# A change to a kernel

A Trainium2 kernel in raw Bass. Each change is traced through the code before it is run; then its result is given, and at the end why.

## The inputs

From the reference program:

~~~python
kernel_name = 'mk_vit_tower_postln_d2_tok_img768_r4_590d81'
~~~

The reference program's inputs, by name, type and shape:

~~~text
x: float32 [32, 96, 96, 3]
L0_tok_W_proj: float32 [768, 192]
L0_tok_b_proj: float32 [192]
L0_tok_cls_token: float32 [1, 1, 192]
L0_tok_pos_embedding: float32 [37, 192]
L0_attn_U_Q: float32 [96, 192]
L0_attn_V_Q: float32 [192, 96]
L0_attn_U_K: float32 [96, 192]
L0_attn_V_K: float32 [192, 96]
L0_attn_U_V: float32 [96, 192]
L0_attn_V_V: float32 [192, 96]
L0_attn_bias_q: float32 [192]
L0_attn_bias_k: float32 [192]
L0_attn_bias_v: float32 [192]
L0_attn_M_U: float32 [16, 64]
L0_attn_M_V: float32 [64, 16]
L0_ffn_slots: float32 [64, 192]
L0_ffn_scale: float32 [64]
L0_ffn_fc1_weight: float32 [64, 192, 768]
L0_ffn_fc1_bias: float32 [64, 768]
L0_ffn_fc2_weight: float32 [64, 768, 192]
L0_ffn_fc2_bias: float32 [64, 192]
L0_ffn_norm_weight: float32 [192]
L1_attn_Wq: float32 [192, 384]
L1_attn_Wk: float32 [192, 384]
L1_attn_Wv: float32 [192, 192]
L1_attn_lambda_p: float32 [12, 1, 1]
L1_attn_Wo: float32 [192, 192]
L1_attn_bo: float32 [192]
L1_ffn_P: float32 [8, 192, 16]
L1_ffn_C: float32 [8, 64, 16]
L1_ffn_W1: float32 [8, 64, 16, 32]
L1_ffn_b1: float32 [8, 64, 32]
L1_ffn_W2: float32 [8, 64, 32, 16]
L1_ffn_b2: float32 [8, 64, 16]
L1_ffn_G1: float32 [128, 64]
L1_ffn_g1b: float32 [64]
L1_ffn_G2: float32 [64, 192]
L1_ffn_g2b: float32 [192]
~~~

## The kernel

This version passes the check below. Parts that the changes do not touch are left out, as marked.

~~~python
from contextlib import ExitStack
import concourse.bass as bass
from concourse import mybir
B, T, D = 32, 37, 192
NPATCH = T - 1
PD = 768
PC = PD // 128
NH, HD = 12, 16
HH = NH // 2
FH = D // 2
R0 = 96
RM = 64
SLOTS = 64
HID = 768
HC = HID // 128
PAIRS = B // 2
QP = 4
QB = 2 * QP
QUADS = PAIRS // QP
QT = QB * T
ROWS = 64 + T
GS = 4
GROUPS = SLOTS // GS
TOK = B * T
SEG, SR, SM, SH, SK, SG = 8, 16, 64, 32, 4, 64
CH = SM * SH // 128
TC = 396
TP = 3 * TC
TT = 10
TZ = TT * 128
PARTS = 3
ZR = 6 * SR + PARTS
EPS = 1e-5
TINY = 1e-10
LOW = -3.0e38
WORK = 12310
def tower(nc, io):
    f32 = mybir.dt.float32
    bf16 = mybir.dt.bfloat16
    ALU = mybir.AluOpType
    ACT = mybir.ActivationFunctionType
    AX = mybir.AxisListType.X
    ds = bass.ds
    def spread(ap, axis, n):
        ap = ap.unsqueeze(axis)
        shape = list(ap.shape)
        shape[axis] = n
        return ap.to_broadcast(shape)
    def nth(step, per, n):
        return step * per + n
    def settle(eng, s, value):
        eng.wait_ge(s, value)
        eng.sem_inc(s_settled, 1)
    with ExitStack() as ctx:
        def sb(name, shape, dt=f32):
            return ctx.enter_context(nc.sbuf_tensor(name, shape, dt))
        def sem(name):
            return ctx.enter_context(nc.semaphore(name))
        def dram(name, shape, dt):
            return nc.dram_tensor(name, shape, dt, kind="Internal").ap()
        TALL, SHORT = GS * HID, GS * HID // 2
        FC2 = HC * GS * D
        KH, ZW = 2 * QB * HH * T, SEG * TP // 2
# ... lines 64 to 67 left out
        def tenant(home, rows, at, shape, dt=f32):
            n = 1
            for x in shape:
                n *= x
            words = n // (2 if dt == bf16 else 1)
            ap = home[0:rows, at:at + words]
            if dt != f32:
                ap = ap.bitcast(dt)
            names = "abcde"[:len(shape)]
            kw = {c: x for c, x in zip(names, shape)}
            return ap.rearrange(f"p ({' '.join(names)}) -> p {' '.join(names)}", **kw)
        class Tenants:
            def __init__(self, home, at=0):
                self.home, self.at = home, at
            def __call__(self, shape, dt=f32):
                ap = tenant(self.home, shape[0], self.at, shape[1:], dt)
                n = 1
                for x in shape[1:]:
                    n *= x
                self.at += n // (2 if dt == bf16 else 1)
                assert self.at <= self.home.shape[1], (self.at, self.home.shape)
                return ap
# ... lines 90 to 99 left out
        k_heads1 = tenant(stream, FH, 0, [2, 2, QB, HH, T])
        w1s = tenant(stream, ZR, W1_AT, [SEG, SM * SH], bf16)
        late = Tenants(stream, KH * 2)
        w_q1 = late([FH, 2, 2 * D])
# ... lines 104 to 106 left out
        gate_parts = tenant(stream, 128, 0, [PARTS, 4, TZ], bf16)
        zs = tenant(stream, ZR, PARTS * 4 * TZ // 2, [SEG, TP], bf16)
        ws = tenant(early, PARTS * 32, 0, [2 * SEG, TP], bf16)
        ident = sb("ident", [128, 128])
# ... lines 111 to 148 left out
        work = sb("work", [128, WORK])
# ... lines 150 to 158 left out
        mv = w([128, QP, 2])
        rstd = w([128, QP])
        var_e = w([128, QP])
        h_out = w([128, QP, D])
# ... lines 163 to 166 left out
        H_STRIDE = T
# ... lines 168 to 219 left out
        P = ctx.enter_context(nc.psum_tensor("P", [128, 8, 512], f32))
# ... lines 221 to 236 left out
        NORM = "resid stats mv var rstd h_out"
        TURN = "h_turned h_t"
        ATTENTION = ("q_made k_made v_made q_ready k_ready_a k_ready_v v_ready scores row_max shifted probs "
                     "probs_turned probs_t mixed sums normed")
        def layer_sems(p, *names):
            return {n: sem(f"{p}_{n}") for n in " ".join(names).split()}
        L0 = layer_sems("l0", TURN, ATTENTION, NORM)
# ... lines 244 to 264 left out
        SMALL_LOADS = [
# ... lines 266 to 269 left out
        SMALL = 16 * len(SMALL_LOADS)
        def pe_turn(pe, L, it, src, ready, per, past=0):
            for j in range(QP):
                pe.wait_ge(ready, nth(it, per, past * per + j + 1))
                for kc in range(2):
                    at = ((j % 2) * 2 + kc) * 128
                    mm = pe.transpose(P[0:FH, 4 + j // 2, at:at + ROWS],
                                      src[0:ROWS, j, kc * FH:(kc + 1) * FH], ident[0:ROWS, 0:ROWS])
                if j % 2:
                    mm.then_inc(L["h_turned"], 1)
        def take_turned(eng, copy, L, it, g, dst):
            eng.wait_ge(L["h_turned"], nth(it, 2, g + 1))
            src = P[0:FH, 4 + g, :].rearrange("p (j k e r) -> p j k e r", j=2, k=2, e=2)
            for j in range(2):
                copy(dst[:, :, 4 * g + 2 * j:4 * g + 2 * j + 2, :], src[:, j, :, :, 0:T]).then_inc(L["h_t"], 1)
        def pe_qk(pe, L, it, which, w_q, w_k):
            pe.wait_ge(L["h_t"], nth(it, QP, QP))
            for m in which:
                for w, at, made in ((w_q, 4 * m, "q_made"), (w_k, 4 * m + 2, "k_made")):
                    for mc in range(2):
                        for kc in range(2):
                            mm = pe.matmul(P[0:FH, at + mc, 0:QT], w[:, kc, m * D + mc * FH:m * D + (mc + 1) * FH],
                                           h_t[:, kc, :, :], start=(kc == 0), stop=(kc == 1))
                        mm.then_inc(L[made], 1)
        def v_bank(maps):
            return 6 if maps == 1 else 2
        def pe_v(pe, L, it, maps, w_v):
            if maps == 2:
                pe.wait_ge(L["k_ready_a"], nth(it, HH * maps, HH))
                pe.wait_ge(L["k_ready_v"], nth(it, HH * maps, HH))
            for b in range(QB):
                for e in range(2):
                    for kc in range(2):
                        mm = pe.matmul(P[64 * e:64 * e + T, v_bank(maps) + b // 4, (b % 4) * FH:(b % 4 + 1) * FH],
                                       h_t[:, kc, b, :], w_v[:, kc, e * FH:(e + 1) * FH],
                                       start=(kc == 0), stop=(kc == 1), skip_group_check=True)
                if b % 4 == 3:
                    mm.then_inc(L["v_made"], 1)
# ... lines 308 to 322 left out
        def pe_turn_probs(pe, L, it, maps, u):
            pe.wait_ge(L["probs"], nth(it, QP * maps, u + 1))
            if u == 0 and maps == 1:
                pe.wait_ge(L["v_ready"], nth(it, 4, 4))
            for hp in range(HH):
                mm = pe.transpose(P[:, 4 + 2 * (u % 2) + hp // 3, (hp % 3) * ROWS:(hp % 3 + 1) * ROWS],
                                  probs[0:ROWS, u % 2, hp, :, :].rearrange("p a k -> p (a k)"), ident[0:ROWS, 0:ROWS])
            mm.then_inc(L["probs_turned"], 1)
        def pe_mix(pe, L, it, maps, u):
# ... lines 332 to 335 left out
            if u >= 2:
                pe.wait_ge(L["normed"], nth(it, QP * maps, u - 1))
            for e in range(2):
                for hp in range(HH):
# ... lines 340 to 344 left out
        def pe_attention(pe, L, it, maps, k_heads, after_first=None, before_turn=None, beside_mix=None):
            U = QP * maps
# ... lines 347 to 359 left out
        def act_q(act, L, it, maps, which, bias, k_heads):
            for m in which:
                for mc in range(2):
                    act.wait_ge(L["q_made"], nth(it, 2 * maps, 2 * m + mc + 1))
                    act.activation(q_t[:, m, mc, :], P[0:FH, 4 * m + mc, 0:QT], ACT.Identity,
                                   bias=0.0 if bias is None else bias[:, mc:mc + 1]).then_inc(L["q_ready"], 1)
                act.wait_ge(L["k_made"], nth(it, 2 * maps, 2 * m + 1))
                for h in range(HH):
                    act.activation(k_heads[:, m, 0, :, h, :], P[0:FH, 4 * m + 2, 0:QT].rearrange("p (b t) -> p b t", t=T),
                                   ACT.Identity, scale=hmask[:, h:h + 1],
                                   bias=0.0 if bias is None else bias_km[:, 0, h:h + 1]).then_inc(L["k_ready_a"], 1)
        def dve_k(dve, L, it, maps, which, bias, k_heads):
            for m in which:
                dve.wait_ge(L["k_made"], nth(it, 2 * maps, 2 * m + 2))
                for h in range(HH):
                    src = P[0:FH, 4 * m + 3, 0:QT].rearrange("p (b t) -> p b t", t=T)
                    if bias is None:
                        ins = dve.tensor_scalar(k_heads[:, m, 1, :, h, :], src, hmask[:, h:h + 1], None, ALU.mult)
                    else:
                        ins = dve.tensor_scalar(k_heads[:, m, 1, :, h, :], src, hmask[:, h:h + 1],
                                                bias_km[:, 1, h:h + 1], ALU.mult, ALU.add)
                    ins.then_inc(L["k_ready_v"], 1)
# ... lines 382 to 394 left out
        def dve_softmax(dve, L, it, maps, u):
            src = P[0:ROWS, u % 2, 0:NH * T].rearrange("p (h k) -> p h k", k=T)
            dve.wait_ge(L["scores"], nth(it, QP * maps, u + 1))
            dve.tensor_reduce(row_max[0:ROWS, u % 2, :], src, AX, ALU.max).then_inc(L["row_max"], 1)
            dve.wait_ge(L["row_max"], nth(it, QP * maps, u + 1))
            if u >= 2:
                dve.wait_ge(L["probs"], nth(it, QP * maps, u - 1))
            dve.tensor_tensor(shifted[0:ROWS, u % 2, :, :], src, spread(row_max[0:ROWS, u % 2, :], 2, T),
                              ALU.subtract).then_inc(L["shifted"], 1)
        def act_exp(act, L, it, maps, u):
            act.wait_ge(L["shifted"], nth(it, QP * maps, u + 1))
            act.activation(probs[0:ROWS, u % 2, :, :, 0:T].rearrange("p a b k -> p (a b) k"), shifted[0:ROWS, u % 2, :, :],
                           ACT.Exp, scale=HD ** -0.5).then_inc(L["probs"], 1)
        def act_probs_t(act, L, it, maps, u):
            act.wait_ge(L["probs_turned"], nth(it, QP * maps, u + 1))
            if u >= 2:
                act.wait_ge(L["mixed"], nth(it, QP * maps, u - 1))
            act.activation(probs_t[:, u % 2, :, :].rearrange("p (g h) t -> p g (h t)", g=2),
                           P[:, 4 + 2 * (u % 2):6 + 2 * (u % 2), 0:3 * ROWS], ACT.Copy).then_inc(L["probs_t"], 1)
        def act_attention(act, L, it, maps, after_first=None):
            U = QP * maps
            for k in range(U + 1):
                if k < U:
                    act_exp(act, L, it, maps, k)
                if k == 0 and after_first:
                    after_first()
                if k >= 1:
                    act_probs_t(act, L, it, maps, k - 1)
        def dve_norm(dve, L, it, maps, u):
            j, m = u // maps, u % maps
            U = QP * maps
# ... lines 426 to 438 left out
            out = out.rearrange("p (h d) -> p h d", d=HD)
            dve.tensor_tensor(out, o[:, :, 0:HD], spread(by, 2, HD), ALU.mult).then_inc(L["normed"], 1)
            if m:
                dve.wait_ge(L["normed"], nth(it, U, u + 1))
                dve.tensor_tensor(attn[0:ROWS, j, :], attn[0:ROWS, j, :], attn2[0:ROWS, j % 2, :],
                                  ALU.subtract).then_inc(L["mapped"], 1)
        def dve_attention(dve, L, it, maps, between=None):
            U = QP * maps
            for k in range(U + 2):
                if k < U:
                    dve_softmax(dve, L, it, maps, k)
                if between and k in between:
                    between[k]()
                if k >= 2:
                    dve_norm(dve, L, it, maps, k - 2)
        def pe_turn_rows(pe, it, src, ready, turned, bank):
            for j in range(QP):
                pe.wait_ge(ready, nth(it, QP, j + 1))
                for kc in range(2):
                    at = ((j % 2) * 2 + kc) * ROWS
                    mm = pe.transpose(P[0:FH, bank + j // 2, at:at + ROWS], src[0:ROWS, j, kc * FH:(kc + 1) * FH],
                                      ident[0:ROWS, 0:ROWS])
                if j % 2:
                    mm.then_inc(turned, 1)
        def take_rows(act, it, turned, taken, bank):
            for g in range(2):
                act.wait_ge(turned, nth(it, 2, g + 1))
                act.copy(tok_t[:, 2 * g:2 * g + 2, :, :].rearrange("p j k t -> p (j k t)"),
                         P[0:FH, bank + g, 0:4 * ROWS]).then_inc(taken, 1)
        def dve_ln(dve, L, it, src, dst):
            ln_moments(dve, L, it, src)
            ln_scale(dve, L, it, src, dst)
        def ln_moments(dve, L, it, src):
            for j in range(QP):
                dve.wait_ge(L["resid"], nth(it, QP, j + 1))
                dve.bn_stats(stats[0:ROWS, j, :], src[0:ROWS, j, :]).then_inc(L["stats"], 1)
            for j in range(QP):
                settle(dve, L["stats"], nth(it, QP, j + 1))
                dve.bn_aggr(mv[0:ROWS, j, :], stats[0:ROWS, j, :]).then_inc(L["mv"], 1)
        def ln_scale(dve, L, it, src, dst):
            dve.wait_ge(L["rstd"], nth(it, 1, 1))
            for j in range(QP):
                dve.tensor_scalar(dst[0:ROWS, j, :], src[0:ROWS, j, :], mv[0:ROWS, j, 0:1], rstd[0:ROWS, j:j + 1],
                                  ALU.subtract, ALU.mult).then_inc(L["h_out"], 1)
        def pool_rstd(pool, L, it):
            settle(pool, L["mv"], nth(it, QP, QP))
            pool.tensor_scalar(var_e[0:ROWS, :], mv[0:ROWS, :, 1], EPS, None, ALU.add).then_inc(L["var"], 1)
            pool.wait_ge(L["var"], nth(it, 1, 1))
            pool.tensor_tensor(rstd[0:ROWS, :], var_e[0:ROWS, :], negh[0:ROWS, :], ALU.pow).then_inc(L["rstd"], 1)
        fc2_b = sb("fc2_b", [GS, 2, D])
        w = Tenants(stream, PARTS * 4 * TZ // 2 + ZW)
# ... lines 490 to 510 left out
        s_ht = sem("s_hidden_t")
        s_fo = sem("s_slots_out_made")
        s_yo = sem("s_slots_out_taken")
        s_yd = [sem("s_slots_out_stored_even"), sem("s_slots_out_stored_odd")]
# ... lines 515 to 524 left out
        LO = layer_sems("lo", NORM, TURN)
# ... lines 526 to 528 left out
        s_hb = sem("s_h_in_and_bias")
        s_h3 = sem("s_h3_kept")
        s_x3p = sem("s_x3_turned")
        s_w1s = sem("s_w1_stacked")
# ... lines 533 to 537 left out
        s_zs = sem("s_z_parts_stacked")
        s_set = sem("s_mlp_ones_set")
        s_zb = sem("s_mlp_padding_set")
        s_zt = sem("s_z_tile")
        s_sc = sem("s_scores_made")
        s_sr = sem("s_scores_taken")
# ... lines 544 to 564 left out
        s_o2 = sem("s_out2_made")
        s_out = [sem("s_out_stored_even"), sem("s_out_stored_odd")]
        def load_fc1(sp, u, g):
            w = io["fc1"][g]
            sp.dma_start(fc1_tall[:, u], w[0:64].rearrange("r k j h -> (r k) j h")).then_inc(s_fc1[u], 16)
            sp.dma_start(fc1_short[:, u],
                         w[64:FH].rearrange("r k (a j) h -> (r k a) j h", a=2)).then_inc(s_fc1[u], 16)
            sp.dma_start(fc1_b[:, u, :], w[FH:FH + 1, 0].rearrange("o j h -> (o j) h")).then_inc(s_fc1[u], 16)
        def moe_sync_first(sp):
            for g in range(2):
                load_fc1(sp, g, g)
                sp.dma_start(fc2[:, g], io["fc2"][g]).then_inc(s_fc2[g], 16)
                sp.dma_start(fc2_b[:, g, :], io["fc2_b"][g]).then_inc(s_fc2[g], 16)
        def moe_sync(sp):
            def store(g, u):
                sp.dma_start(y_dram.rearrange("s b d -> (s b) d")[ds(g * 128, 128), :], y_out[:, u, :]).then_inc(s_yd[u], 16)
            with sp.Fori(1, GROUPS // 2) as it:
                for u in range(2):
                    sp.wait_ge(s_hid, it * 2 + (u - 1))
                    load_fc1(sp, u, it * 2 + u)
                    sp.wait_ge(s_fo, it * 2 + (u - 1))
                    sp.dma_start(fc2[:, u], io["fc2"][it * 2 + u]).then_inc(s_fc2[u], 16)
                    sp.dma_start(fc2_b[:, u, :], io["fc2_b"][it * 2 + u]).then_inc(s_fc2[u], 16)
                    sp.wait_ge(s_yo, it * 2 + (u - 1))
                    store(it * 2 + (u - 2), u)
            for g in (GROUPS - 2, GROUPS - 1):
                sp.wait_ge(s_yo, g + 1)
                store(g, g % 2)
            for dst, name in ((w_q1, "w_q1"), (w_k1, "w_k1"), (w_v1, "w_v1"), (w_o1, "w_o1")):
                sp.dma_start(dst, io[name]).then_inc(s_late, 16)
            for u in range(2):
                sp.wait_ge(s_yd[u], 16 + 16 * (GROUPS // 2))
            for e in range(2):
                sp.dma_start(y2[64 * e:64 * e + SLOTS, :, :],
# ... lines 599 to 602 left out
            sp.wait_ge(s_split_out, 16 * 5)
            w1v = w1_dram.rearrange("n (s r) c -> n r s c", r=SR)
            for k, part in enumerate((0, 0, 0, 1, 1, 2)):
                sp.dma_start(w1s[SR * k:SR * (k + 1), :, :], w1v[part]).then_inc(s_w1s, 16)
            b1v = b1_dram.rearrange("n (o s a) c -> n o s (a c)", o=1, s=SEG)
            for part in range(PARTS):
                sp.dma_start(w1s[6 * SR + part:6 * SR + part + 1, :, :], b1v[part]).then_inc(s_w1s, 16)
        def moe_pe(pe):
            def first(it, u):
# ... lines 612 to 627 left out
            def second(it, u):
# ... lines 629 to 637 left out
                for c in range(HC):
                    for j in range(GS):
                        mm = pe.matmul(P[32 * j:32 * j + B, 6 + u, 0:D], hidden_t[:, u, c, B * j:B * (j + 1)],
                                       fc2[:, u, c, j, :], start=False, stop=(c == HC - 1), skip_group_check=True)
                mm.then_inc(s_fo, 1)
            first(0, 0)
            with pe.Fori(0, GROUPS // 2 - 1) as it:
                first(it, 1)
                second(it, 0)
                first(it + 1, 0)
                second(it, 1)
            first(GROUPS // 2 - 1, 1)
            second(GROUPS // 2 - 1, 0)
            second(GROUPS // 2 - 1, 1)
        def moe_act(act):
            act.wait_ge(s_yt, 2 + 2 * QUADS)
            def stage(it, u):
                act.copy(tall_ring[:, u, :],
                         y_tall[:, ds(it * 2 * GS + u * GS, GS), :].rearrange("p s b -> p (s b)")).then_inc(s_yr, 1)
                for a in range(2):
                    act.activation(short_ring[:, u, a * 2 * B:(a + 1) * 2 * B],
                                   y_short[:, ds(it * GS + u * (GS // 2), GS // 2), :].rearrange("p s b -> p (s b)"),
                                   ACT.Copy, scale=pair_rows[:, a:a + 1]).then_inc(s_yr, 1)
            def active(it, u):
                act.wait_ge(s_hid, nth(it, 2, u + 1))
                act.activation(hidden[:, u, :, :], P[:, 2 * u:2 * u + 2, 0:HID // 2], ACT.Gelu).then_inc(s_act, 1)
            stage(0, 0)
            stage(0, 1)
            with act.Fori(0, GROUPS // 2 - 1) as it:
                for u in range(2):
                    active(it, u)
                    stage(it + 1, u)
            for u in range(2):
                active(GROUPS // 2 - 1, u)
        def moe_dve(dve):
            with dve.Fori(0, GROUPS // 2) as it:
                for u in range(2):
                    dve.wait_ge(s_hp, nth(it, 2, u + 1))
                    dve.tensor_copy(hidden_t[:, u, :, :].rearrange("p (a c) s -> p a (c s)", a=2),
                                    P[:, 4:6, 0:3 * 128]).then_inc(s_ht, 1)
                    dve.wait_ge(s_fo, nth(it, 2, u + 1))
                    dve.wait_ge(s_yd[u], nth(it, 16, 16))
                    dve.tensor_copy(y_out[:, u, :], P[:, 6 + u, 0:D]).then_inc(s_yo, 1)
        def split_pool(pool):
            def parts(rows, cols, out, base):
                src, left = split_in[0:rows, 0:cols], split_left[0:rows, 0:cols]
                pool.tensor_copy(out[:, 0, :], src).then_inc(s_split, 1)
                pool.wait_ge(s_split, base + 1)
                pool.tensor_tensor(left, src, out[:, 0, :], ALU.subtract).then_inc(s_split, 1)
                pool.wait_ge(s_split, base + 2)
                pool.tensor_copy(out[:, 1, :], left).then_inc(s_split, 1)
                pool.wait_ge(s_split, base + 3)
                pool.tensor_tensor(out[:, 2, :], left, out[:, 1, :], ALU.subtract).then_inc(s_split, 1)
                pool.wait_ge(s_split, base + 4)
# ... lines 692 to 713 left out
        MIX = NH * (HD + 1)
        def steps(eng, step):
            step(0, True, False)
            with eng.Fori(1, QUADS - 1) as it:
                step(it, False, False)
            step(QUADS - 1, False, True)
        def l1_pe(pe):
            def combine(quad, j):
                pe.wait_ge(s_cr, nth(quad, 1, 1))
                pe.matmul(P[0:ROWS, 2 + j % 2, MIX:MIX + D], comb_r[:, j, :],
                          y2[:, ds(quad * QP + j, 1), :].rearrange("p a d -> p (a d)"),
                          start=True, stop=True, skip_group_check=True).then_inc(s_mix, 1)
            def turn_x3(quad):
                for j in range(QP):
                    pe.wait_ge(LO["h_out"], nth(quad, QP, j + 1))
                    for kc in range(2):
                        at = ((j % 2) * 2 + kc) * 128
                        mm = pe.transpose(P[0:FH, 4 + j // 2, at:at + ROWS], h_out[0:ROWS, j, kc * FH:(kc + 1) * FH],
                                          ident[0:ROWS, 0:ROWS])
                    if j % 2:
                        mm.then_inc(LO["h_turned"], 1)
# ... lines 735 to 739 left out
                def x3_taken():
                    pe.wait_ge(LO["h_t"], nth(it, QP, QP))
# ... lines 742 to 765 left out
        def l1_dve(dve):
            def combined(quad, j):
                dve.wait_ge(s_mix, nth(quad, QP, j + 1))
                dve.tensor_tensor(xn[0:ROWS, j:j + 1, :], P[0:ROWS, 2 + j % 2, MIX:MIX + D].unsqueeze(1),
                                  h1_all[0:ROWS, ds(quad * QP + j, 1), :], ALU.add).then_inc(L0["resid"], 1)
            def start(quad):
                take_turned(dve, dve.tensor_copy, L1, quad, 1, h_t)
                dve_k(dve, L1, quad, 2, (0,), None, k_heads1)
            def step(it, first, last):
# ... lines 775 to 777 left out
                def with_bias():
                    if not first:
                        dve.wait_ge(s_h3, it)
                    dve.tensor_tensor(h_out[0:ROWS, :, :], h_in[0:ROWS, :, :], spread(rowc[0:ROWS, 4, :], 1, QP),
                                      ALU.add).then_inc(s_hb, 1)
# ... lines 783 to 786 left out
                    def scale():
                        dve.wait_ge(s_hb, nth(it, 1, 1))
                        ln_scale(dve, L0, it + (QUADS + 1), xn, h_in)
# ... lines 790 to 807 left out
            steps(dve, step)
            ln_scale(dve, LO, QUADS - 1, attn, h_out)
            take_x3(dve, dve.tensor_copy, QUADS - 1, 1)
        def take_x3(eng, copy, quad, g):
            eng.wait_ge(LO["h_turned"], nth(quad, 2, g + 1))
            src = P[0:FH, 4 + g, :].rearrange("p (j k e r) -> p j k e r", j=2, k=2, e=2)
            for j in range(2):
                copy(x3_t[:, :, ds(quad * QB + (4 * g + 2 * j), 2), :], src[:, j, :, :, 0:T]).then_inc(LO["h_t"], 1)
        def l1_act(act):
            def step(it, first, last):
                act_q(act, L1, it, 2, (1,), None, k_heads1)
                act_attention(act, L1, it, 2, None if first else lambda: take_x3(act, act.copy, it - 1, 0))
                if not last:
                    take_turned(act, act.copy, L1, it + 1, 0, h_t)
                take_rows(act, it, s_at, s_att, 6)
                if not last:
                    act_q(act, L1, it + 1, 2, (0,), None, k_heads1)
            act.activation(lam[:, :], lam[:, :], ACT.Exp).then_inc(s_lam, 1)
            take_turned(act, act.copy, L1, 0, 0, h_t)
            act_q(act, L1, 0, 2, (0,), None, k_heads1)
            steps(act, step)
            take_x3(act, act.copy, QUADS - 1, 0)
        def l1_pool(pool):
            def stage(quad):
                pool.tensor_copy(comb_r[:, :, :], combine_all[:, ds(quad * QP, QP), :]).then_inc(s_cr, 1)
            def step(it, first, last):
                if not last:
                    pool.wait_ge(s_mix, nth(it, QP, QP))
                    stage(it + 1)
                    pool_rstd(pool, L0, it + (QUADS + 1))
                pool_rstd(pool, LO, it)
                pool.wait_ge(LO["h_out"], nth(it, QP, QP))
                pool.tensor_tensor(h3_all[0:ROWS, ds(it * QP, QP), :], h_out[0:ROWS, :, :],
                                   spread(rowc[0:ROWS, 5, :], 1, QP), ALU.add).then_inc(s_h3, 1)
            pool.wait_ge(s_ct, QUADS)
            stage(0)
            pool_rstd(pool, L0, QUADS)
            steps(pool, step)
        def prep_pe(pe):
            pe.wait_ge(s_small, SMALL)
            pe.matmul(P[0:FH, 0, 0:FH], m_u[:, :], m_v[:, :], start=True, stop=True).then_inc(s_prep_pe, 1)
            for kc in range(2):
                pe.matmul(P[0:FH, 1, kc * D:(kc + 1) * D], v_k_t[:, kc * FH:(kc + 1) * FH], u_k[:, :], start=True, stop=True)
                mm = pe.matmul(P[0:FH, 6, kc * D:(kc + 1) * D], v_v_t[:, kc * FH:(kc + 1) * FH], u_v[:, :], start=True, stop=True)
            mm.then_inc(s_prep_pe, 1)
            pe.wait_ge(s_prep_dve, 1)
            for hc in range(2):
                pe.matmul(P[0:R0, 7, hc * FH:(hc + 1) * FH], u_q_t[:, hc, :], mixer[:, :], start=True, stop=True)
            pe.matmul(P[0:FH, 0, 256:258], mixer[:, :], bias_qk[:, 0, :], start=True, stop=True).then_inc(s_prep_pe, 1)
            pe.wait_ge(s_prep_dve, 2)
            for kc in range(2):
                mm = pe.matmul(P[0:FH, 4, kc * D:(kc + 1) * D], v_q_t[:, kc * FH:(kc + 1) * FH], u_qm[:, :], start=True, stop=True)
            mm.then_inc(s_prep_pe, 1)
            pe.wait_ge(s_slot_dir, 1)
            for kc in range(2):
                mm = pe.transpose(P[0:FH, 5, kc * SLOTS:(kc + 1) * SLOTS], slot_dir[:, kc * FH:(kc + 1) * FH],
                                  ident[0:SLOTS, 0:SLOTS])
            mm.then_inc(s_prep_pe, 1)
        def prep_dve(dve):
            dve.memset(P[:, :, :], 0.0).then_inc(s_psum0, 1)
            dve.memset(negh[:, :], -0.5).then_inc(s_consts, 1)
            dve.memset(v_blk[:, :, :, :], 0.0).then_inc(s_vz, 1)
            dve.memset(cw[:, :, :], 0.0).then_inc(s_consts, 1)
            dve.memset(probs[:, :, :, :, :], 0.0).then_inc(s_consts, 1)
            for a in range(2):
                dve.memset(xn_pair[a], 0.0).then_inc(s_consts, 1)
            dve.wait_ge(s_vz, 1)
            dve.memset(v_blk[0:T, :, :, HD:HD + 1], 1.0).then_inc(s_consts, 1)
            dve.memset(v_blk[64:64 + T, :, :, 2 * HD + 1:2 * HD + 2], 1.0).then_inc(s_consts, 1)
            dve.wait_ge(s_small, SMALL)
            dve.tensor_reduce(pair_rows[:, :], ident[:, :].rearrange("p (q a) -> p a q", a=2), AX,
                              ALU.add).then_inc(s_prep_misc, 1)
            dve.tensor_tensor(embed_add[:, :], rowc[:, 0, :], rowc[:, 1, :], ALU.add).then_inc(s_prep_misc, 1)
            dve.tensor_tensor(bias_km[:, :, :], spread(bias_qk[:, 1, :], 2, HH), spread(hmask[:, :], 1, 2),
                              ALU.mult).then_inc(s_prep_misc, 1)
# ... lines 883 to 899 left out
        PREP_MISC = 8
        def prep_pool(pool):
            pool.wait_ge(s_slot_sum, 1)
            pool.wait_ge(s_consts, 7)
            pool.tensor_scalar(slot_n[:, 1:2], slot_n[:, 0:1], TINY, None, ALU.max).then_inc(s_prep_pool, 1)
            pool.wait_ge(s_prep_pool, 1)
            pool.tensor_tensor(slot_n[:, 2:3], slot_n[:, 1:2], negh[0:SLOTS, 0:1], ALU.pow).then_inc(s_prep_pool, 1)
        def l0_steps(eng, step):
            with eng.Fori(0, QUADS - 1) as it:
                step(it, False)
            step(QUADS - 1, True)
        def embed(pe, quad):
            pe.wait_ge(s_patches, nth(quad, 16, 16))
            for j in range(QP):
                for e in range(2):
                    for c in range(PC):
                        mm = pe.matmul(P[64 * e:64 * e + T, 2 + j // 2, (j % 2) * D:(j % 2 + 1) * D],
                                       patches[:, c, 2 * j + e, :], w_patch[:, c, :],
                                       start=(c == 0), stop=(c == PC - 1), skip_group_check=True)
                mm.then_inc(s_emb, 1)
        def l0_pe(pe):
            pe.wait_ge(s_prep_misc, PREP_MISC)
            pe.wait_ge(s_consts, 7)
            def start(quad):
                pe_turn(pe, L0, quad, h_in, s_hin, QP)
                pe_qk(pe, L0, quad, (0,), w_q0, w_k0)
            def step(it, last):
                def slot_inputs_taken():
                    pe.wait_ge(s_yt, nth(it, 2, 2))
                pe_attention(pe, L0, it, 1, k_heads0, before_turn=slot_inputs_taken)
                if not last:
                    pe.wait_ge(L0["normed"], nth(it, QP, QP))
                    embed(pe, it + 1)
                pe_turn_rows(pe, it, tok, s_tok, s_tokp, 4)
# ... lines 934 to 983 left out
        def take_y(copy, it, y, part, n):
            dst = y[:, :, ds(it * QB, QB)].rearrange("p s (j e) -> p e j s", e=2)
            for e in range(2):
                ins = copy(dst[:, e], P[:, 2 + part + 2 * e, 0:QP * n].rearrange("p (j s) -> p j s", j=QP))
            ins.then_inc(s_yt, 1)
        def crossed(row):
            return row.rearrange("t (r k) -> t k r", k=2)
        def by_half(row):
            return row.rearrange("t (k r) -> t k r", k=2)
        def l0_dve(dve):
            dve.wait_ge(s_prep_misc, PREP_MISC)
            def embedded(quad):
                for g in range(2):
                    dve.wait_ge(s_emb, nth(quad, QP, 2 * g + 2))
                    dve.tensor_tensor(h_in[0:ROWS, 2 * g:2 * g + 2, :],
                                      P[0:ROWS, 2 + g, 0:2 * D].rearrange("p (j d) -> p j d", j=2),
                                      spread(embed_add[0:ROWS, :], 1, 2), ALU.add).then_inc(s_hin, 2)
            def step(it, last):
                dve_attention(dve, L0, it, 1)
                for j in range(QP):
                    dve.wait_ge(L0["normed"], nth(it, QP, j + 1))
                    dve.tensor_tensor(attn[0:ROWS, j, :], attn[0:ROWS, j, :], h_in[0:ROWS, j, :],
                                      ALU.add).then_inc(L0["resid"], 1)
# ... lines 1007 to 1120 left out
        CHUNKS = [(n * TC, min(TC, TOK - n * TC)) for n in range(3)]
        SPLIT = 4
        UNITS = [(sq, hh, c, j) for sq in range(2) for hh in range(2) for c in range(CH // 2) for j in range(4)]
        NU = len(UNITS)
        AHEAD = 2
        STACKED = 16 * 4 * PARTS
        PRODUCTS = [(0, 0), (0, 1), (1, 0), (0, 2), (1, 1), (2, 0)]
        def mlp_sync(sp):
            sp.wait_ge(LO["h_t"], QP + QP * QUADS)
            sp.wait_ge(s_h3, QUADS)
            sp.dma_start(w2[:, :, :, :], io["w2"]).then_inc(s_w2, 16)
            sp.wait_ge(s_zp, SPLIT)
            sp.dma_start(z_dram.rearrange("n p t -> p n t"), z_parts[:, :, :]).then_inc(s_zd, 16)
            sp.wait_ge(s_zd, 16)
            zv = z_dram.rearrange("n (s r) t -> n r s t", r=SR)
            for k, part in enumerate((0, 1, 2, 0, 1, 0)):
                sp.dma_start(zs[SR * k:SR * (k + 1), :, :], zv[part]).then_inc(s_zs, 16)
            for n in range(3):
                if n:
# ... lines 1140 to 1148 left out
        def tile_pairs(eng, step):
            with eng.Fori(0, TT // 2 - 1) as it:
                step(it, False)
            step(TT // 2 - 1, True)
        def mlp_pe(pe):
# ... lines 1154 to 1161 left out
            def scores(pair):
                for u in range(2):
                    pe.wait_ge(s_zt, nth(pair, 2, u + 1))
                    pe.matmul(P[:, 4 + u, :], z_tile[:, u, :], score_w[:, :], start=True, stop=True).then_inc(s_sc, 1)
            def step(it, last):
                if not last:
                    pe.wait_ge(s_sr, nth(it, 2, 2))
                    scores(it + 1)
                for u in range(2):
                    pe.wait_ge(s_gate, nth(it, 2, u + 1))
                    for sg in range(4):
                        mm = pe.transpose(P[:, 6 + u, sg * 128:(sg + 1) * 128], gate[:, u, sg * 128:(sg + 1) * 128],
                                          ident[:, :])
                    mm.then_inc(s_gt, 1)
# ... lines 1176 to 1178 left out
            pe.wait_ge(s_w1s, 16 * 9)
            pe.wait_ge(s_set, 1)
            pe.wait_ge(s_split, 26)
            pe.wait_ge(s_w2, 16)
            with pe.Fori(0, 3) as it:
                pe.wait_ge(s_ws, nth(it, STACKED, STACKED))
                def hidden_rows(n):
                    sq, hh, c, j = UNITS[n]
                    seg, i = 4 * sq + j, hh * (CH // 2) + c
                    if n == 0:
                        pe.wait_ge(s_ot, nth(it, 1, 1))
                    if n >= 3:
                        pe.wait_ge(s_ua, nth(it, NU, n - 2))
                    pe.matmul(P[:, n % 3, 0:TC], w1s[:, seg, i * 128:(i + 1) * 128], zs[:, seg, ds(it * TC, TC)],
                              start=True, stop=True).then_inc(s_u1, 1)
                def gate_rows(n):
                    sq, hh, c, j = UNITS[n]
                    seg = 4 * sq + j
                    if n >= 3:
                        pe.wait_ge(s_ug, nth(it, NU, n - 2))
                    pe.matmul(P[:, 3 + n % 3, 0:TC], gate_sel[:, c, :], ws[:, 2 * seg + hh, ds(it * TC, TC)],
                              start=True, stop=True).then_inc(s_bc, 1)
                def last_bias(sq):
                    pe.wait_ge(s_ac, nth(it, 2, sq + 1))
                    for sg in (2 * sq, 2 * sq + 1):
                        for k, (g, b) in enumerate(PRODUCTS):
                            pe.matmul(P[:, 6 + sq, 0:TC], b2s[:, b, sg, :], gate_parts[:, g, sg, ds(it * TC, TC)],
                                      start=(sg == 2 * sq and k == 0), stop=False, skip_group_check=True)
                def expert_out(n):
                    sq, hh, c, j = UNITS[n]
                    seg, i = 4 * sq + j, hh * (CH // 2) + c
                    pe.wait_ge(s_ug, nth(it, NU, n + 1))
                    pe.matmul(P[32 * j:32 * j + 32, 6 + sq, 0:TC], w2[:, i, seg, :], gated[:, n % 8, :],
                              start=False, stop=(hh == 1 and c == CH // 2 - 1), skip_group_check=True).then_inc(s_u2, 1)
                for k in range(AHEAD):
                    hidden_rows(k)
                for n in range(0, NU + 4, 4):
                    for k in range(n, min(n + 4, NU)):
                        if k + AHEAD < NU:
                            hidden_rows(k + AHEAD)
                        gate_rows(k)
                    if n in (0, NU // 2):
                        last_bias(n // (NU // 2))
                    if n >= 4:
                        for k in range(n - 4, n):
                            expert_out(k)
                pe.wait_ge(s_ac, nth(it, 2, 4))
                for sq in range(2):
                    mm = pe.matmul(P[0:SG, 0, 0:TC], out1_w[:, sq, :], mlp_out[:, sq, :], start=(sq == 0), stop=(sq == 1))
                mm.then_inc(s_o1, 1)
        def mlp_act(act):
            act.wait_ge(LO["h_out"], QP * QUADS)
            for n, (at, cols) in enumerate(CHUNKS):
                act.wait_ge(s_z, n + 1)
                act.copy(z[:, at:at + cols], P[:, n, 0:cols]).then_inc(s_zc, 1)
            act.wait_ge(s_zc, 3)
            act.wait_ge(s_set, 1)
            def stage_tiles(pair):
                for u in range(2):
                    act.copy(z_tile[:, u, :], z[:, ds(pair * 256 + u * 128, 128)]).then_inc(s_zt, 1)
            def take_scores(pair):
                for u in range(2):
                    act.wait_ge(s_sc, nth(pair, 2, u + 1))
                    act.copy(scored[:, u, 0, :, 0:SM], P[:, 4 + u, :].rearrange("p (s m) -> p s m", m=SM)).then_inc(s_sr, 1)
            def step(it, last):
                if not last:
                    stage_tiles(it + 1)
                for u in range(2):
                    act.wait_ge(s_t4, nth(it, 4, 2 * u + 2))
                    act.activation(top_e[:, u, :, :], top_e[:, u, :, :], ACT.Exp).then_inc(s_ge, 1)
                    act.wait_ge(s_sh, nth(it, 2, u + 1))
                    act.activation(gate_e[:, u, :], gate_e[:, u, :], ACT.Exp).then_inc(s_ge, 1)
                if not last:
                    act.wait_ge(s_rp, nth(it, 2, 2))
                    take_scores(it + 1)
                for u in range(2):
                    act.wait_ge(s_gt, nth(it, 2, u + 1))
                    act.copy(gate_parts[:, 0, :, ds(it * 256 + u * 128, 128)],
                             P[:, 6 + u, :].rearrange("p (s t) -> p s t", s=4)).then_inc(s_g0, 1)
                for u in range(2):
                    act.wait_ge(s_gl, nth(it, 2, u + 1))
                    act.copy(gate_parts[:, 1, :, ds(it * 256 + u * 128, 128)],
                             gate_left[:, u, :].rearrange("p (s t) -> p s t", s=4)).then_inc(s_g1, 1)
            stage_tiles(0)
            take_scores(0)
            tile_pairs(act, step)
            act.wait_ge(s_g2, TT)
            with act.Fori(0, 3) as it:
                for n in range(NU):
                    act.wait_ge(s_u1, nth(it, NU, n + 1))
                    if n >= 4:
                        act.wait_ge(s_ug, nth(it, NU, n - 3))
                    act.activation(act_out[:, n % 4, :], P[:, n % 3, 0:TC], ACT.Gelu_apprx_tanh).then_inc(s_ua, 1)
                    if n == NU // 2 + 7:
                        act.wait_ge(s_u2, nth(it, NU, NU // 2))
                        act.copy(mlp_out[:, 0, :], P[:, 6, 0:TC]).then_inc(s_ac, 1)
                act.wait_ge(s_u2, nth(it, NU, NU))
                act.copy(mlp_out[:, 1, :], P[:, 7, 0:TC]).then_inc(s_ac, 1)
                act.wait_ge(s_o1, nth(it, 1, 1))
                act.activation(out_t[:, ds(it * TC, TC)], P[0:SG, 0, 0:TC], ACT.Gelu_apprx_tanh,
                               bias=out1_b[:, 0:1]).then_inc(s_ot, 1)
        def mlp_dve(dve):
            dve.wait_ge(LO["h_out"], QP * QUADS)
            dve.memset(z[:, TOK:TZ], 0.0).then_inc(s_zb, 1)
            dve.wait_ge(LO["h_t"], QP + QP * QUADS)
            dve.wait_ge(s_h3, QUADS)
            for u in range(2):
                dve.memset(scored[:, u, 0, :, SM:SM + SK], LOW).then_inc(s_zb, 1)
                dve.memset(top4[:, u, :, SK:2 * SK], LOW).then_inc(s_zb, 1)
            dve.memset(zs[6 * SR:ZR, :, :], 1.0).then_inc(s_set, 1)
            dve.wait_ge(s_zb, 1)
            dve.wait_ge(s_zc, 3)
            dve.tensor_copy(z_parts[:, 0, :], z[:, 0:TP]).then_inc(s_zp, 1)
            dve.wait_ge(s_zp, 1)
            dve.tensor_tensor(z_left[:, :], z[:, 0:TP], z_parts[:, 0, :], ALU.subtract).then_inc(s_zp, 1)
            dve.wait_ge(s_zp, 2)
            dve.tensor_copy(z_parts[:, 1, :], z_left[:, :]).then_inc(s_zp, 1)
            dve.wait_ge(s_zp, 3)
            dve.tensor_tensor(z_parts[:, 2, :], z_left[:, :], z_parts[:, 1, :], ALU.subtract).then_inc(s_zp, 1)
            dve.wait_ge(s_zb, 5)
            with dve.Fori(0, TT // 2) as it:
                for u in range(2):
                    settle(dve, s_sr, nth(it, 2, u + 1))
                    for s in range(SEG):
                        mx = dve.max(top8[:, u, s, :], scored[:, u, 0, s, 0:SM])
                    mx.then_inc(s_mx, 1)
                    dve.wait_ge(s_mx, nth(it, 2, u + 1))
                    dve.tensor_copy(top4[:, u, :, 0:SK], top8[:, u, :, 0:SK]).then_inc(s_t4, 1)
                    dve.tensor_tensor(top_e[:, u, :, :], top8[:, u, :, 0:SK], top8[:, u, :, 0:1].to_broadcast([128, SEG, SK]),
                                      ALU.subtract).then_inc(s_t4, 1)
                    settle(dve, s_t4, nth(it, 4, 2 * u + 1))
                    for s in range(SEG):
                        rp = dve.match_replace(scored[:, u, 1, s, :], top4[:, u, s, :], scored[:, u, 0, s, :], LOW)
                    rp.then_inc(s_rp, 1)
                for u in range(2):
                    dve.wait_ge(s_ge, nth(it, 4, 2 * u + 1))
                    dve.tensor_reduce(gate_sum[:, u, 0, :], top_e[:, u, :, :], AX, ALU.add).then_inc(s_gs, 1)
                    dve.wait_ge(s_gs, nth(it, 6, 3 * u + 1))
                    dve.reciprocal(gate_sum[:, u, 1, :], gate_sum[:, u, 0, :]).then_inc(s_gs, 1)
                    dve.wait_ge(s_ge, nth(it, 4, 2 * u + 2))
                    dve.wait_ge(s_rp, nth(it, 2, u + 1))
                    g = gate[:, u, :].rearrange("p (s m) -> p s m", m=SM)
                    dve.scalar_tensor_tensor(g, scored[:, u, 1, :, 0:SM], LOW,
                                             gate_e[:, u, :].rearrange("p (s m) -> p s m", m=SM),
                                             ALU.is_equal, ALU.mult).then_inc(s_gs, 1)
                    dve.wait_ge(s_gs, nth(it, 6, 3 * u + 3))
                    dve.tensor_tensor(g, g, spread(gate_sum[:, u, 1, :], 2, SM), ALU.mult).then_inc(s_gate, 1)
# ... lines 1326 to 1338 left out
        def mlp_pool(pool):
            pool.wait_ge(s_zd, 16)
            with pool.Fori(0, TT // 2) as it:
                for u in range(2):
                    pool.wait_ge(s_mx, nth(it, 2, u + 1))
                    pool.tensor_tensor(gate_e[:, u, :].rearrange("p (s m) -> p s m", m=SM), scored[:, u, 0, :, 0:SM],
                                       top8[:, u, :, 0:1].to_broadcast([128, SEG, SM]), ALU.subtract).then_inc(s_sh, 1)
                for u in range(2):
                    pool.wait_ge(s_g1, nth(it, 2, u + 1))
                    at = ds(it * 256 + u * 128, 128)
                    pool.tensor_tensor(gate_parts[:, 2, :, at], gate_left[:, u, :].rearrange("p (s t) -> p s t", s=4),
                                       gate_parts[:, 1, :, at], ALU.subtract).then_inc(s_g2, 1)
        summed, normed = (attn, xn), (h_out, h_in)
        def last_pe(pe):
            for q in range(QUADS):
                if q == 0:
                    pe.wait_ge(s_ot, 4)
                if q >= 2:
                    pe.wait_ge(LO["resid"], QP * (QUADS + q - 1))
                for j in range(QP):
                    for e in range(2):
                        b = q * QB + 2 * j + e
                        mm = pe.matmul(P[64 * e:64 * e + T, 2 + 2 * (q % 2) + j // 2, (j % 2) * D:(j % 2 + 1) * D],
                                       out_t[:, b * T:(b + 1) * T], out2_w[:, :], start=True, stop=True,
                                       skip_group_check=True)
                    if j % 2:
                        mm.then_inc(s_o2, 1)
        def last_dve(dve):
            def residual(q):
                if q >= 2:
                    dve.wait_ge(LO["h_out"], QP * (QUADS + q - 1))
                for g in range(2):
                    dve.wait_ge(s_o2, 2 * q + g + 1)
                    dve.tensor_tensor(summed[q % 2][0:ROWS, 2 * g:2 * g + 2, :],
                                      P[0:ROWS, 2 + 2 * (q % 2) + g, 0:2 * D].rearrange("p (j d) -> p j d", j=2),
                                      h3_all[0:ROWS, q * QP + 2 * g:q * QP + 2 * g + 2, :], ALU.add).then_inc(LO["resid"], 2)
            residual(0)
            ln_moments(dve, LO, QUADS, summed[0])
            for q in range(QUADS):
                if q + 1 < QUADS:
                    residual(q + 1)
                if q >= 2:
                    dve.wait_ge(s_out[q % 2], 32 * (q // 2))
                ln_scale(dve, LO, QUADS + q, summed[q % 2], normed[q % 2])
                if q + 1 < QUADS:
                    ln_moments(dve, LO, QUADS + q + 1, summed[(q + 1) % 2])
        def last_pool(pool):
            for q in range(QUADS):
                pool_rstd(pool, LO, QUADS + q)
        def last_sync(sp):
            out = io["out"].rearrange("(q j e) t d -> q e t j d", j=QP, e=2)
            for q in range(QUADS):
                sp.wait_ge(LO["h_out"], QP * (QUADS + q + 1))
                for e in range(2):
                    sp.dma_start(out[q, e], normed[q % 2][64 * e:64 * e + T, :, :]).then_inc(s_out[q % 2], 16)
            for u in range(2):
                sp.wait_ge(s_out[u], 32 * (QUADS // 2))
        block = ctx.enter_context(nc.Block())
        @block.sync
        def _(sp):
            l0_sync(sp)
            moe_sync(sp)
            mlp_sync(sp)
            last_sync(sp)
        @block.tensor
        def _(pe):
            pe.wait_ge(s_wpatch, 16)
            pe.wait_ge(s_psum0, 1)
            embed(pe, 0)
            prep_pe(pe)
            l0_pe(pe)
            moe_pe(pe)
            l1_pe(pe)
            mlp_pe(pe)
            last_pe(pe)
        @block.vector
        def _(dve):
            prep_dve(dve)
            l0_dve(dve)
            moe_dve(dve)
            l1_dve(dve)
            mlp_dve(dve)
            last_dve(dve)
        @block.scalar
        def _(act):
            l0_act(act)
            moe_act(act)
            l1_act(act)
            mlp_act(act)
        @block.gpsimd
        def _(pool):
            prep_pool(pool)
            l0_pool(pool)
            split_pool(pool)
            l1_pool(pool)
            mlp_pool(pool)
            last_pool(pool)
def layout(x, np, **w):
    f = np.float32
    W = {k: np.asarray(v) for k, v in w.items()}
# ... lines 1439 to 1469 left out
    d["m_u"] = np.ascontiguousarray(np.tile(W["L0_attn_M_U"].T, (1, HH)))
    d["m_v"] = np.ascontiguousarray(np.tile(W["L0_attn_M_V"], (1, HH)))
# ... lines 1472 to 1477 left out
    d["w_o1"] = halves(W["L1_attn_Wo"])
    w = W["L0_ffn_fc1_weight"].reshape(GROUPS, GS, 2, FH, HID)
    fc1 = np.zeros((GROUPS, FH + 1, 2, GS, HID), f)
    fc1[:, :FH] = w.transpose(0, 3, 2, 1, 4)
    fc1[:, FH, 0] = W["L0_ffn_fc1_bias"].reshape(GROUPS, GS, HID)
    d["fc1"] = fc1
    w = W["L0_ffn_fc2_weight"].reshape(GROUPS, GS, HC, 128, D)
    d["fc2"] = np.ascontiguousarray(w.transpose(0, 3, 2, 1, 4))
    d["fc2_b"] = W["L0_ffn_fc2_bias"].reshape(GROUPS, GS, D)
    d["slot_sel"] = np.repeat(np.eye(GS, dtype=f), 32, axis=1)
    d["w1"] = np.ascontiguousarray(W["L1_ffn_W1"].transpose(0, 2, 1, 3).reshape(SEG * SR, SM * SH))
    d["b1"] = W["L1_ffn_b1"].reshape(128, 128)
    b2 = np.zeros((4, 2, SM, 4, 32), f)
    for s in range(SEG):
        b2[s // 2, s % 2, :, s % 4, :SR] = W["L1_ffn_b2"][s]
    d["b2"] = np.ascontiguousarray(b2.reshape(4, 128, 128).transpose(1, 0, 2)).reshape(128, 512)
    w = np.zeros((4, SH, CH, SEG, 32), f)
    w[..., :SR] = W["L1_ffn_W2"].reshape(SEG, CH, 4, SH, SR).transpose(2, 3, 1, 0, 4)
    d["w2"] = w.reshape(128, CH, SEG, 32)
    d["z_proj"] = halves(np.ascontiguousarray(W["L1_ffn_P"].transpose(1, 0, 2).reshape(D, SEG * SR)))
    sc = np.zeros((SEG, SR, SEG, SM), f)
    for s in range(SEG):
        sc[s, :, s] = W["L1_ffn_C"][s].T
# ... lines 1501 to 1505 left out
    g1 = np.zeros((4, 32, 2, SG), f)
    g1[:, :SR] = W["L1_ffn_G1"].reshape(2, 4, SR, SG).transpose(1, 2, 0, 3)
    d["out1_w"] = g1.reshape(128, 2, SG)
    d["out1_b"] = W["L1_ffn_g1b"].reshape(SG, 1)
    d["out2_w"] = W["L1_ffn_G2"]
    return d
def kernel(**inputs):
# ... lines 1513 to 1518 left out
    for name, a in layout(np=_np, **inputs).items():
        a = _np.ascontiguousarray(a)
        arrays[f"in_{name}_dram"] = a
        io[name] = nc.dram_tensor(f"in_{name}_dram", a.shape, _mybir.dt.from_np(a.dtype), kind="ExternalInput").ap()
    io["out"] = nc.dram_tensor("out_0_dram", (B, T, D), _mybir.dt.float32, kind="ExternalOutput").ap()
# ... lines 1524 to 1527 left out
~~~

## The check

Each version is built for the chip and then run in the instruction-level simulator with its race detector on. The run must end, and the outputs must be finite and agree with the reference within bounds. A version can fail by a data race, a semaphore race, a deadlock, NaN or inf, wrong values, a read of memory that it has not written, or a refusal by the build. The simulator fills memory that was never written with NaN and refuses most reads of bytes that still belong to an earlier tile.

## Change 1, to the kernel above

~~~diff
--- before.py
+++ after.py
@@ -842,6 +842,10 @@
             pool.wait_ge(s_ct, QUADS)
             stage(0)
             pool_rstd(pool, L0, QUADS)
+            pool.wait_ge(s_fo, GROUPS)
+            pool.wait_ge(L0["rstd"], QUADS + 1)
+            pool.memset(zs[6 * SR:ZR, :, :], 1.0).then_inc(s_set, 1)
+            pool.wait_ge(s_set, 1)
             steps(pool, step)
         def prep_pe(pe):
             pe.wait_ge(s_small, SMALL)
@@ -1232,7 +1236,7 @@
                 act.wait_ge(s_z, n + 1)
                 act.copy(z[:, at:at + cols], P[:, n, 0:cols]).then_inc(s_zc, 1)
             act.wait_ge(s_zc, 3)
-            act.wait_ge(s_set, 1)
+            act.wait_ge(s_h3, QUADS)
             def stage_tiles(pair):
                 for u in range(2):
                     act.copy(z_tile[:, u, :], z[:, ds(pair * 256 + u * 128, 128)]).then_inc(s_zt, 1)
@@ -1285,7 +1289,6 @@
             for u in range(2):
                 dve.memset(scored[:, u, 0, :, SM:SM + SK], LOW).then_inc(s_zb, 1)
                 dve.memset(top4[:, u, :, SK:2 * SK], LOW).then_inc(s_zb, 1)
-            dve.memset(zs[6 * SR:ZR, :, :], 1.0).then_inc(s_set, 1)
             dve.wait_ge(s_zb, 1)
             dve.wait_ge(s_zc, 3)
             dve.tensor_copy(z_parts[:, 0, :], z[:, 0:TP]).then_inc(s_zp, 1)
@@ -1378,7 +1381,7 @@
                 if q + 1 < QUADS:
                     residual(q + 1)
                 if q >= 2:
-                    dve.wait_ge(s_out[q % 2], 32 * (q // 2))
+                    dve.wait_ge(s_out[q % 2], 64 * (q // 2))
                 ln_scale(dve, LO, QUADS + q, summed[q % 2], normed[q % 2])
                 if q + 1 < QUADS:
                     ln_moments(dve, LO, QUADS + q + 1, summed[(q + 1) % 2])
@@ -1390,9 +1393,10 @@
             for q in range(QUADS):
                 sp.wait_ge(LO["h_out"], QP * (QUADS + q + 1))
                 for e in range(2):
-                    sp.dma_start(out[q, e], normed[q % 2][64 * e:64 * e + T, :, :]).then_inc(s_out[q % 2], 16)
+                    for a, b in ((0, 32), (32, T)):
+                        sp.dma_start(out[q, e, a:b], normed[q % 2][64 * e + a:64 * e + b, :, :]).then_inc(s_out[q % 2], 16)
             for u in range(2):
-                sp.wait_ge(s_out[u], 32 * (QUADS // 2))
+                sp.wait_ge(s_out[u], 64 * (QUADS // 2))
         block = ctx.enter_context(nc.Block())
         @block.sync
         def _(sp):
~~~

### Trace

1. The diff, hunk by hunk.
 - `l1_pool`: after `pool_rstd(pool, L0, QUADS)`, Pool waits `s_fo >= GROUPS` and `L0["rstd"] >= QUADS + 1`, memsets `zs[6 * SR:ZR]` with an increment of `s_set`, and waits for it.
 - `mlp_act`: `act.wait_ge(s_set, 1)` becomes `act.wait_ge(s_h3, QUADS)`.
 - `mlp_dve`: the `zs` memset and its `s_set` increment go.
 - `last_dve`: the reuse wait on `s_out` goes from 32 to 64 times `q // 2`.
 - `last_sync`: each store of 37 partitions becomes two, rows 0:32 and 32:37, and the final wait becomes 64 * (QUADS // 2).

2. Constants: PAIRS = 16, QUADS = 4, GROUPS = 16, ZR = 99. `zs` starts at word 3*4*1280/2 = 7680 of `stream` and holds 8*1188/2 = 4752 words, so it spans 7680..12432. The memset touches partitions 96, 97 and 98.

3. Who used those bytes before? The expert weights have sizes TALL 3072, SHORT 1536 and FC2 4608 words per buffer, and probably live in `stream`; their homes are left out. The last reader of such weights is the PE. `second` ends with `mm.then_inc(s_fo, 1)`, and it runs for (0,0),(0,1) through (7,0),(7,1), which is 16 increments. MATMULs complete in program order, so `s_fo >= 16` also covers every earlier `first`. Loads into those buffers were awaited by the PE before use. For the `y_out` stores, Pool has just passed `L0["mv"]` at nth(4,4,4) = 20. That needs `combined` sums, which need `y2`, which was loaded after both `s_yd` waits. The earlier tenants are thus finished.

4. Can something write or read the three rows between the memset and the MLP? `k_heads1` has FH = 96 rows, partitions 0..95, at words 0..7104. `w_q1` has 96 rows at 7104..7872. It overlaps `zs` in words 7680..7872, but only on partitions 0..95. The tenants of lines 104 to 106 are left out. The later cursor `Tenants(stream, 7680 + 4752)` starts at 12432, just past `zs`. `w1s` must coexist with `zs` during `hidden_rows`, so it is elsewhere, and its own rows 96:99 are other words. `gate_parts` ends at 7680. The z DMAs fill `zs[SR * k:SR * (k + 1)]` for k = 0..5, partitions 0..95. The ones survive on everything printed.

5. Is the Pool operand legal? It is an SBUF bf16 memset of [3, 8, 1188] starting at partition 96, inside the tensor; no PSUM is involved. The next Pool instruction is behind `pool.wait_ge(s_set, 1)`, and no Pool instruction reads these rows.

6. Do the new Pool waits block? `L0["rstd"]` gets one increment per `pool_rstd` on L0: four in layer 0, and the call with it = QUADS gives the fifth, so the value 5 is reached. `s_fo` is already 16, because the L1 residual depends on the finished experts. `s_set` gets exactly one increment. The PE wait `pe.wait_ge(s_set, 1)` before the MLP loop is met, and it orders the memset before each `zs` read. No cycle arises.

7. ACT loses the ordering that `s_set` carried. First, the padding `z[:, TOK:TZ]`, columns 1184..1279: which ACT read needs it? Tile 9 is columns 1152..1279, staged by `stage_tiles(4)` in step(3). ACT has passed `s_t4` waits in steps 0 to 2 by then, and the DVE produced those after `dve.wait_ge(s_zb, 5)`. `stage_tiles(0)` reads 0..255, which is ACT's own output behind `s_zc >= 3`. That is ordered.

8. Second, `take_scores(0)` writes `scored[:, u, 0, :, 0:SM]` while the DVE may still memset `scored[:, u, 0, :, SM:SM + SK]`. The bytes are disjoint, though interleaved: 64 against 4 columns per segment. Could the detector treat a strided range as overlap? The passing kernel already has ACT and DVE write interleaved pieces of one tensor without order: `take_turned` with g = 0 on ACT and g = 1 on DVE writes `dst[:, :, 4 * g + ...]` across both halves of `h_t`. Distinct SBUF bytes written by ACT and the DVE are therefore accepted. The DVE reads `scored` only after its own `s_zb >= 5` wait and `settle` on `s_sr`.

9. Third, the bytes under `scored` and `z_tile` may have had L1 readers; their homes are not printed. Pool's last reads of `h_out` are covered by the new `s_h3 >= 4`: `step` increments once per quad, four in all. That also implies all `LO["h_out"]`. PE and DVE use is covered through `s_z >= 3`: the z matmuls need all of `x3_t`, whose last pieces are the DVE and ACT `take_x3` copies. The exact PE wait is in the omitted lines 1154 to 1161. DVE work before its final `take_x3` precedes it in queue order, and that copy waits for `LO["h_turned"]`, the last PE turns. The old wait delivered these same events, and no L1 reader unique to it appears in the printed code.

10. Does `s_h3` stall ACT? Pool's last step needs `LO["mv"]` and `LO["h_out"]`, both from the DVE inside `l1_dve`. These do not depend on `mlp_act`. No cycle.

11. Output stores. `out[q, e]` is [37, 4, 192]; `out[q, e, a:b]` is [32, 4, 192] or [5, 4, 192]. The sources `normed[...][64*e + a:64*e + b]` are partitions 0:32, 32:37, 64:96 and 96:101, with matching shapes. All 37 rows are covered exactly once.

12. Counts: each q gives 2*2*16 = 64 on `s_out[q % 2]`. q = 2 waits `s_out[0] >= 64`, and q = 3 waits `s_out[1] >= 64`. Could q = 2 increments fill an unfinished q = 0? SP issues q = 2 only after `LO["h_out"]` from the `ln_scale` behind that wait, so no. The final wait is 128 per parity, two quads of 64. The Trainium skill's DMA page says only the full increment means the data has landed, and these waits ask for the full sum.

13. Weighing. Every changed count agrees, and each deleted order that ACT still needs is replaced by `s_h3`, `s_z` or `s_t4`. The riskiest new access is Pool's early memset of `zs` rows 96:99, closed against old readers by `pool.wait_ge(s_fo, GROUPS)` and against later tenants by their 96-row height. What remains is the unprinted tenant layout. The forecast is that the version passes.

Verdict before the run: it passes the check (chance of passing: 84 in 100).

### Result

The version passed the check. It also gave the right result on a Trainium2 chip.

## Why change 1 passed

A near version failed with a data race:

~~~text
RaceCondition: Single-core race (core 0)
WRITE(work) without proper synchronization with prior op READ(work) which is Pool instruction #107, but this WRITE is only synchronized with Pool instructions through #106.
Prior Instruction I-7352 :  PL TensorTensor wait:S[lo_h_out]>=16 out=[dt.float32@h1_all_set+2304:[[3072, 101], [1, 768]]] in=[dt.float32@work_set+5200:[[12310, 101], [1, 768]], dt.float32@rowc_set+960:[[1152, 101], [0, 4], [1, 192]]] op=AluOpType.add  update:S[s_h3_kept]++1
[cut]
~~~

From that version to this one:

~~~diff
--- before.py
+++ after.py
@@ -1237,5 +1237,5 @@
                 act.copy(z[:, at:at + cols], P[:, n, 0:cols]).then_inc(s_zc, 1)
             act.wait_ge(s_zc, 3)
-            act.wait_ge(s_set, 1)
+            act.wait_ge(s_h3, QUADS)
             def stage_tiles(pair):
                 for u in range(2):
~~~

The easiest place to break was ACT's start on the MLP. In the passing kernel DVE ran `dve.wait_ge(s_h3, QUADS)` before the `zs` memset that incremented `s_set`, so ACT's `act.wait_ge(s_set, 1)` also meant that Pool's last read of `h_out` was complete. The change moves the memset to Pool before `steps(pool, step)`; `s_set` then says nothing about the four later quads.

The near version kept that wait. Its message names Pool's `TensorTensor` I-7352, which waits `lo_h_out` >= 16, reads `work` at 5200 and increments `s_h3_kept`: the last quad's `h3_all` add reading `h_out`. The write to `work` is ordered only through Pool #106, one short. The message does not name the writer; it is likely an ACT copy into `z_tile` or `scored`, whose homes are not printed. `act.wait_ge(LO["h_out"], QP * QUADS)` shows that `h_out` was written, not that Pool had read it.

`act.wait_ge(s_h3, QUADS)` needs all four increments, each attached to such an add, so it covers I-7352. The deciding rule comes from the code and the message: a semaphore orders only what precedes its increment. The version with this line passed the simulator and gave the right result on the chip.

The trace in hindsight. The forecast was right. Step 9 decided it: `s_h3 >= 4` covers "Pool's last reads of `h_out`", the read named in the message. The recounts hold: 7680, 4752, 12432, 7104 and 7872 words, 20 for `mv`, 5 for `s_zb`, 64 and 128 for `s_out`. Step 13 called the early memset the riskiest access, while the near run failed because ACT's unchanged `s_set` wait no longer covered Pool's last read. Steps 3, 4 and 9 rested on left-out homes and tenants, step 9 also on an unprinted PE wait, and step 6 on layer 0's unprinted `pool_rstd` calls. The pass settles for the checker the tenants over `zs` and the interleaved `scored` writes; the chip run shows only a right result.

To carry over. When an instruction that increments a semaphore moves earlier or to another engine, list every wait on that semaphore and what the old increment implied beyond its own write, then check that each waiter still gets those orders, such as another engine's last read of reused bytes.
